# A change to a kernel

A Trainium2 kernel in raw Bass. Each change is traced through the code before it is run; then its result is given, and at the end why.

## The inputs

The reference program's inputs, by name, type and shape:

~~~text
x: float32 [6250, 256]
src: int32 [106250]
dst: int32 [106250]
L0_gnn_W: float32 [256, 256]
L0_gnn_att_src: float32 [4, 64]
L0_gnn_att_dst: float32 [4, 64]
L0_gnn_bias: float32 [256]
L0_ffn_gamma: float32 [256]
L0_ffn_beta: float32 [256]
L0_ffn_Wr: float32 [256, 8]
L0_ffn_br: float32 [8]
L0_ffn_W1: float32 [8, 256, 512]
L0_ffn_b1: float32 [8, 512]
L0_ffn_W2: float32 [8, 512, 256]
L0_ffn_b2: float32 [8, 256]
L1_gnn_W_in: float32 [256, 256]
L1_gnn_b_in: float32 [256]
L1_gnn_W_agg: float32 [3, 256, 256]
L1_gnn_W_self: float32 [3, 256, 256]
L1_gnn_b_hid: float32 [3, 256]
L1_gnn_W_out: float32 [256, 256]
L1_gnn_b_out: float32 [256]
L1_ffn_gate_w: float32 [256, 8]
L1_ffn_gate_b: float32 [8]
L1_ffn_w1: float32 [8, 256, 1024]
L1_ffn_b1: float32 [8, 1024]
L1_ffn_w2: float32 [8, 1024, 256]
L1_ffn_b2: float32 [8, 256]
~~~

## The kernel

This version passes the check below. Parts that the changes do not touch are left out, as marked.

~~~python
import numpy as np
import concourse.bass as bass
from concourse import mybir
from contextlib import ExitStack
F32 = mybir.dt.float32
F32R = mybir.dt.float32r
BF16 = mybir.dt.bfloat16
I32 = mybir.dt.int32
U32 = mybir.dt.uint32
U8 = mybir.dt.uint8
ALU = mybir.AluOpType
ACT = mybir.ActivationFunctionType
AX = mybir.AxisListType
P = 128
# ... lines 15 to 28 left out
U, R = 4, 4
# ... lines 30 to 45 left out
BJ = 7
BP = -(-(-(-E // P)) // BJ)
# ... lines 48 to 54 left out
GB = 16
# ... lines 56 to 80 left out
def setup(g):
    nc = g.nc
    with Stage(g.nc) as s:
# ... lines 84 to 86 left out
        def _(dve):
            dve.memset(g.X[:, NT - 1, :], 0.0)
            dve.memset(g.ones[:, :], 1.0)
            dve.memset(g.ident[:, :], 0.0).then_inc(built, 1)
        @block.gpsimd
        def _(pool):
# ... lines 93 to 95 left out
            pool.affine_select(out=g.ident[:, :], in_=g.ident[:, :], compare_op=ALU.not_equal, fill=1.0,
# ... lines 97 to 99 left out
            pool.affine_select(out=g.upto[:, :], in_=g.ones[:, :], compare_op=ALU.is_ge, fill=0.0,
                               base=0, pattern=[[1, P]], channel_multiplier=-1)
def edge_blocks(g, again=False):
# ... lines 103 to 105 left out
    with Stage(nc) as s:
# ... lines 107 to 113 left out
        before = sb("before", [BP, 1], I32)
# ... lines 115 to 119 left out
        n, upto, start = sb("n", [BP, BJ]), sb("upto", [BP, BJ]), sb("start", [BP, BJ])
# ... lines 121 to 129 left out
        ps = s.enter_context(nc.psum_tensor("ea_ps" if again else "eb_ps", [P, 8, 512], F32))
# ... lines 131 to 169 left out
        def _(dve):
# ... lines 171 to 173 left out
            with needed(dve):
# ... lines 175 to 196 left out
                link(dve.tensor_tensor_scan(upto[:, :], n[:, :], n[:, :], 0.0, ALU.add, ALU.bypass))
                dve.sem_inc(counted, 1)
                link(dve.tensor_tensor(start[:, :], upto[:, :], n[:, :], ALU.subtract))
# ... lines 200 to 230 left out
        def _(pe):
            with needed(pe):
# ... lines 233 to 235 left out
                nc.tensor.matmul(ps[0:BP, 0, 0:1], g.before[0:BP, 0:BP], upto[:, BJ - 1:BJ], start=True, stop=True).then_inc(prefixed, 1)
# ... lines 237 to 248 left out
                for w in range(2):
                    for c in range(CP):
                        ins = nc.tensor.transpose(ps[:, 4 + 2 * w + c // 4, (c % 4) * P:(c % 4 + 1) * P], ends[:, c, w, :], g.ident[:, :])
# ... lines 252 to 278 left out
        ps = s.enter_context(nc.psum_tensor("rs_ps", [P, 2, 512], F32))
# ... lines 280 to 379 left out
        self.engine, self.sem, self.per, self.base, self.i, self.m = engine, sem, per, 0, 0, 0
# ... lines 381 to 390 left out
class NodeStage:
    def __init__(self, g, name, s, slices, cols, weights, bias, ln=0, fill=None, turn=None,
# ... lines 393 to 398 left out
        stored = [s.semaphore(f"{name}_stored{u}") for u in range(G)] if store else None
# ... lines 400 to 403 left out
        ps = s.enter_context(nc.psum_tensor(f"{name}_ps", [P, G, 512], F32))
# ... lines 405 to 513 left out
        def _(pe):
            with where(pe):
# ... lines 516 to 518 left out
                def body(i, first):
                    for u in range(G):
# ... lines 521 to 523 left out
                        for k in range(slices):
                            ins = nc.tensor.transpose(ps[0:width, u, k * P:(k + 1) * P], rows[:, u, k * width:(k + 1) * width], g.ident[:, :])
# ... lines 526 to 543 left out
def att_weights(g):
    nc = g.nc
    with Stage(g.nc) as s:
# ... lines 547 to 558 left out
        ps = s.enter_context(nc.psum_tensor("att_ps", [P, 6, 512], F32))
# ... lines 560 to 600 left out
        def _(pe):
            pe.wait_ge(loaded, 16 * (1 + 2 * HEADS))
            for c in range(KD):
                for k in range(KD):
                    ins = nc.tensor.transpose(ps[:, c, k * P:(k + 1) * P], w[:, k, c * P:(c + 1) * P], g.ident[:, :])
# ... lines 606 to 613 left out
            for c in range(KD):
                for k in range(KD):
                    ins = nc.tensor.transpose(ps[:, 3 + c, k * P:(k + 1) * P], w1[:, k, c * P:(c + 1) * P], g.ident[:, :])
# ... lines 617 to 620 left out
                for c in range(KD):
                    nc.tensor.matmul(ps[:, 3 + k, :], wt1[:, c, k * P:(k + 1) * P], both(c), start=c == 0, stop=c == KD - 1)
            for c in range(KD):
                ins = nc.tensor.matmul(ps[0:1, 5, :], b1[:, c:c + 1], both(c), start=c == 0, stop=c == KD - 1)
            ins.then_inc(product1, 1)
def gat_rows(g, halves):
    with Stage(g.nc) as s:
        out = s.enter_context(g.nc.sbuf_tensor("gr_out", [P, G, WROW], F32))
        def setup_dve(dve, w, ready):
            dve.memset(out[:, :, D + HEADS:D + HEADS + 1], 1.0)
            dve.memset(out[:, :, D + HEADS + 1:WROW], 0.0)
            dve.tensor_copy(w[:, :, D:D + 2 * HEADS], g.wa[:, :, :]).then_inc(ready, 1)
        def finish(act, u, t, i, first, ps):
            act.copy(out[:, u, 0:D + HEADS], ps[:, 0:D + HEADS])
            return act.copy(tile_at(halves, t), ps[:, D:D + 2 * HEADS])
        NodeStage(g, "gr", s, KD, D + 2 * HEADS, [(0, KD, g.inp["L0_gnn_W"])], None, ln=1, finish=finish,
                  setup_dve=setup_dve, store=Store((tiles_of(g.gtable), lambda u: out[:, u, :])))
def tile_registers(engine, g, name):
    return [engine.alloc_register(f"{name}{k}") for k in range(U)]
def load_tiles(engine, regs, tile_of, n, per=U):
    engine.load(regs, tile_of[0:1, bass.ds(n * per, len(regs))])
    return [engine.snap(r, min_val=0, max_val=NT - 1) for r in regs]
class Links:
    def __init__(self, engine, sem, per):
        self.engine, self.sem, self.per, self.base, self.k = engine, sem, per, 0, 0
    def group(self, n):
        self.base, self.k = self.per * n, 0
    def mark(self, instruction):
        self.k += 1
        instruction.then_inc(self.sem, 1)
        return self.k
    def need(self, k):
        self.engine.wait_ge(self.sem, self.base + k)
def from_first(engine, sem, value):
    if not isinstance(value, int) or value > 0:
        engine.wait_ge(sem, value)
def written_out(step, tail):
    for n in range(tail):
        step(n, n % RING, lambda off, n=n: (n + off) // RING)
def gat_sum(g, halves, acc, top, own):
    nc = g.nc
    H1 = HEADS + 1
    GH = GB * H1
    SB = GB // U
    with Stage(nc) as s:
        (idx_ready, oh_ready, oh_turned, oht_ready, sc_ready, sc_turned, parts_ready, parts_turned, es_ready,
         cm_ready, cm_taken, maxed, m_ready, r_ready, rescaled, spread, sp_taken, arg_ready, exp_ready,
         by_dve, by_act, ohf_ready, product, added, chain, chain2, begun) = sems(
            nc, s, "gs", "idx_ready oh_ready oh_turned oht_ready sc_ready sc_turned parts_ready parts_turned es_ready "
            "cm_ready cm_taken maxed m_ready r_ready rescaled spread sp_taken arg_ready exp_ready "
            "by_dve by_act ohf_ready product added chain chain2 begun")
        zero_ready, zeroed = sems(nc, s, "gs", "zero_ready zeroed")
        landed = sems(nc, s, "gs", "landed0 landed1 landed2")
        neg_in = sems(nc, s, "gs", "neg_in0 neg_in1 neg_in2")
        sb = lambda n, sh, d=F32: s.enter_context(nc.sbuf_tensor("gs_" + n, sh, d))
        rows = sb("rows", [P, RING, GB, WROW])
        idx = sb("idx", [P, RING, GB], U32)
        oh = sb("oh", [P, RING, GB, P], BF16)
        oht = sb("oht", [P, GB, P], BF16)
        ohf = sb("ohf", [P, 2, U, P])
        iota = sb("iota", [P, P], BF16)
        ident = sb("ident", [P, P], BF16)
        neg = sb("neg", [GH, RING, P + 1], BF16)
        sc = sb("sc", [P, H1, GB])
        run, last = sb("run", [GH, P]), sb("last", [GH, P])
        parts = sb("parts", [GH, 3, P], BF16)
        es = sb("es", [P, 3 * GH], BF16)
        cm, pen, cmx = sb("cm", [P, GB, H1]), sb("pen", [P, GB]), sb("cmx", [P, GB, HEADS])
        mx = sb("mx", [P, 2, NT, HEADS])
        raised = sb("raised", [P, NT, HEADS])
        tab = sb("tab", [P, NT, 3, 2 * HEADS], BF16)
        was, fall, scale = sb("was", [P, HEADS]), sb("fall", [P, HEADS]), sb("scale", [P, HEADS])
        sp8 = sb("sp8", [P, GB, 2 * HEADS])
        arg = sb("arg", [P, GB, HEADS])
        zero = sb("zero", [P, D])
        edges_in, padded, keyed, bad_chain = sems(nc, s, "gs", "edges_in padded keyed bad_chain")
        ends = [sb(f"ends{i}", [P, EXT], I32) for i in range(2)]
        same = sb("same", [P, HALO + SC1], BF16)
        key = g.place[:, :].bitcast(F32)
        ahead, behind = (ends[1][:, :].bitcast(BF16)[:, k * SC1:(k + 1) * SC1] for k in range(2))
# ... lines 701 to 706 stand in the diff
            written_out(body, GROUPS)
        def iterations(engine, step):
            written_out(step, GROUPS + 3)
        def within(n, lo, hi):
            return not isinstance(n, int) or lo <= n <= hi
        def slot_row(z, sl):
            return rows[:, (z + (sl >= 8)) % RING, (sl + 8) % GB, :]
        @block.sync
        def _(sp):
            def body(n, z, third):
                if not isinstance(n, int) or n >= RING:
                    sp.wait_ge(parts_ready, n - RING + 1)
                for h in range(H1):
                    sp.dma_start(neg[h * GB:(h + 1) * GB, z, :], g.neg[bass.ds(n * GB, GB), :]).then_inc(neg_in[z], 16)
                if n == 0:
                    sp.wait_ge(zero_ready, 1)
                if n < NT:
                    sp.dma_start(g.adj[n * P:(n + 1) * P, 0:NP].rearrange("p (a c) -> p a c", c=TG),
                                 zero[:, :].bitcast(U8)[:, None, 0:TG].broadcast_to([P, NG, TG])).then_inc(zeroed, 16)
                if n < 3:
                    q = BLOCKS0 * B0 // 3
                    sp.dma_start(g.slots0[n * q:(n + 1) * q, :].rearrange("(p t) d -> p t d", p=P),
                                 zero[:, None, :].broadcast_to([P, q // P, D])).then_inc(zeroed, 16)
            sp.wait_ge(padded, 2)
            for a, name in zip(ends, ("src", "dst")):
                v = g.inp[name]
                lines = lambda first, n: v[first:first + n * SC1].rearrange("(p c) -> p c", c=SC1)
                cells = lambda first, n: v[first:first + n].rearrange("(a c) -> a c", a=1)
                sp.dma_start(a[0:P - 1, HALO:HALO + SC1], lines(0, P - 1)).then_inc(edges_in, 16)
                sp.dma_start(a[P - 1:P, HALO:HALO + TAIL], cells((P - 1) * SC1, TAIL)).then_inc(edges_in, 16)
                sp.dma_start(a[1:P - 1, 0:HALO], lines(SC1 - HALO, P - 2)[:, 0:HALO]).then_inc(edges_in, 16)
                sp.dma_start(a[P - 1:P, 0:HALO], cells((P - 1) * SC1 - HALO, HALO)).then_inc(edges_in, 16)
                sp.dma_start(a[0:P - 2, HALO + SC1:EXT], lines(SC1, P - 2)[:, 0:HALO]).then_inc(edges_in, 16)
                sp.dma_start(a[P - 2:P - 1, HALO + SC1:EXT], cells((P - 1) * SC1, HALO)).then_inc(edges_in, 16)
            groups(sp, body)
            sp.wait_ge(zeroed, 16 * (NT + 3))
        @block.gpsimd
        def _(pool):
            pool.memset(zero[:, :], 0.0).then_inc(zero_ready, 1)
            pool.iota(ends[1][:, :], [[1, EXT]], base=0, channel_multiplier=0).then_inc(padded, 1)
            def body(n, z, third):
                pool.wait_ge(idx_ready, n + 1)
                for q in range(SB):
                    from_first(pool, product, (n - RING) * GB + U * (q + 1))
                    pool.sem_inc(g.settled, 1)
                    for k in range(q * U, (q + 1) * U):
                        pool.indirect_dma_start(rows[:, z, k, :], None, g.gtable,
                                                bass.IndirectOffsetOnAxis(idx[:, z, k:k + 1], 0)).then_inc(landed[z], 16)
            groups(pool, body)
        @block.scalar
        def _(act):
            def indices(n, z):
                act.copy(idx[:, z, :], g.idx0[:, bass.ds(n * GB, GB)]).then_inc(idx_ready, 1)
            def step(m, z, third):
                b, c, d = within(m, 1, GROUPS), within(m, 2, GROUPS + 1), within(m, 3, GROUPS + 2)
                G1, S = m - 1, m - 2
                if isinstance(m, int) and m == 0:
                    indices(0, 0)
                for sl in range(GB):
                    if sl == 0 and b:
                        act.wait_ge(landed[(z - 1) % RING], 16 * GB * (third(-1) + 1))
                        from_first(act, sc_turned, G1)
                        act.copy(sc[:, :, :], rows[:, (z - 1) % RING, :, D:D + H1].rearrange("p b h -> p h b")).then_inc(sc_ready, 1)
                    if sl == 1 and c:
                        act.wait_ge(m_ready, S + 1)
                        act.activation(scale[:, :], fall[:, :], ACT.Exp).then_inc(r_ready, 1)
                    if sl == 2 and within(m, 0, GROUPS - 2):
                        indices(m + 1, (z + 1) % RING)
                    if sl == 6 and b:
                        act.wait_ge(parts_turned, G1 + 1)
                        from_first(act, cm_ready, G1)
                        act.copy(es[:, :], pst[:, 1, 0:3 * GH]).then_inc(es_ready, 1)
                    if sl == 7 and c:
                        act.wait_ge(arg_ready, S + 1)
                        act.activation(rows[:, (z - 2) % RING, :, D:D + HEADS], arg[:, :, :], ACT.Exp).then_inc(exp_ready, 1)
                    if sl in (9, 11, 13, 15) and b:
                        q = (sl - 9) // 2
                        act.wait_ge(oh_turned, SB * G1 + q + 1)
                        if q == 0:
                            from_first(act, spread, G1)
                        act.copy(oht[:, q * U:(q + 1) * U, :].rearrange("p k c -> p (k c)"), pst[:, 0, 0:U * P]).then_inc(oht_ready, 1)
                    if not (d if sl < 8 else c):
                        continue
                    ch = GB * m - 40 + sl
                    if sl % U == 0:
                        batch = SB * m - 10 + sl // U
                        act.wait_ge(oh_ready, batch + 1)
                        from_first(act, product, U * batch - U)
                        k0 = (sl + 8) % GB
                        act.copy(ohf[:, (sl // U) % 2], oh[:, (z + (sl >= 8)) % RING, k0:k0 + U, :]).then_inc(ohf_ready, 1)
                    if sl == 8:
                        act.wait_ge(exp_ready, S + 1)
                    row = slot_row(z, sl)
                    for hd in (2, 3):
                        ins = act.activation(row[:, hd * HD:(hd + 1) * HD], row[:, hd * HD:(hd + 1) * HD], ACT.Copy,
                                             scale=row[:, D + hd:D + hd + 1])
                    ins.then_inc(by_act, 1)
            iterations(act, step)
        @block.tensor
# ... lines 806 to 811 stand in the diff
                for sl in range(GB):
                    if sl == 1 and b:
                        pe.wait_ge(sc_ready, G1 + 1)
                        from_first(pe, cm_taken, G1)
                        pe.sem_inc(g.settled, 1)
                        nc.tensor.transpose(ps[0:GH, MID, 0:P], sc[:, :, :].rearrange("p h b -> p (h b)"), g.ident[:, :]).then_inc(sc_turned, 1)
                    if sl < SB and c:
                        ts = load_tiles(pe, regs, g.tile_of[0], SB * S + sl)
                        pe.wait_ge(oht_ready, SB * S + sl + 1)
                        if sl == 0:
                            pe.wait_ge(m_ready, S + 1)
                            from_first(pe, sp_taken, S)
                        for k in range(U):
                            kk = sl * U + k
                            ins = nc.tensor.matmul(ps[:, SPR, kk * 24:(kk + 1) * 24], oht[:, kk, :],
                                                   tab[:, bass.ds(ts[k], 1), :, :].rearrange("p t a c -> p (t a c)"), start=True, stop=True)
                        if sl == SB - 1:
                            ins.then_inc(spread, 1)
                    if sl == 4 and b:
                        pe.wait_ge(parts_ready, G1 + 1)
                        from_first(pe, es_ready, G1)
                        pe.sem_inc(g.settled, 1)
                        for a in range(3):
                            ins = nc.tensor.transpose(pst[:, 1, a * GH:(a + 1) * GH], parts[:, a, :], ident[0:GH, 0:GH])
                        ins.then_inc(parts_turned, 1)
                    if sl in (6, 7) and b:
                        if sl == 6:
                            pe.wait_ge(es_ready, G1 + 1)
                        for q in ((0, 1), (2, 3))[sl - 6]:
                            pe.wait_ge(oh_ready, SB * G1 + q + 1)
                            for k in range(q * U, (q + 1) * U):
                                ins = nc.tensor.matmul(ps[:, MID, k * 15:(k + 1) * 15], oh[:, (z - 1) % RING, k, :],
                                                       es[:, :].rearrange("p (w b) -> p b w", b=GB)[:, k, :], start=True, stop=True)
                        if sl == 7:
                            ins.then_inc(cm_ready, 1)
                    if sl in (7, 9, 11, 13) and b:
                        q = (sl - 7) // 2
                        from_first(pe, oht_ready, SB * G1 + q)
                        pe.sem_inc(g.settled, 1)
                        for k in range(U):
                            ins = nc.tensor.transpose(pst[:, 0, k * P:(k + 1) * P], oh[:, (z - 1) % RING, q * U + k, :], ident[:, :])
                        ins.then_inc(oh_turned, 1)
                    if not (d if sl < 8 else c):
# ... lines 855 to 860 stand in the diff
                    from_first(pe, added, ch - 3)
                    nc.tensor.matmul(ps[:, sl % U, 0:D + HEADS], ohf[:, (sl // U) % 2, sl % U, :],
                                     slot_row(z, sl)[:, 0:D + HEADS], start=True, stop=True).then_inc(product, 1)
            iterations(pe, step)
        @block.vector
        def _(dve):
            regs = [tile_registers(dve, g, f"gs_tile{w}") for w in range(2)]
            one = [dve.alloc_register("gs_first")]
            v = halves[:, :, HEADS:2 * HEADS]
            mine = slice(HALO, HALO + SC1)
            made = Links(dve, keyed, 0)
            dve.memset(ends[0][:, :], PITCH - 1).then_inc(padded, 1)
            made.need(made.mark(dve.memset(key[:, 0:1], 0.0)))
            def keys():
                dve.wait_ge(edges_in, 192)
                made.need(made.mark(dve.tensor_tensor(key[:, 1:EXT], ends[1][:, 1:EXT], ends[1][:, 0:EXT - 1], ALU.not_equal)))
                made.need(made.mark(dve.tensor_tensor_scan(key, key, key, 0.0, ALU.add, ALU.max)))
                made.need(made.mark(dve.scalar_tensor_tensor(key, key, float(PITCH), ends[0][:, :], ALU.mult, ALU.add)))
                made.need(made.mark(dve.tensor_tensor(same[:, 0:SC1], ends[1][:, mine], ends[1][:, 2 * HALO:EXT], ALU.is_equal)))
                made.need(made.mark(dve.tensor_reduce(g.bad[:, :], same[:, 0:SC1], AX.X, ALU.add)))
                dve.tensor_tensor(g.bad[0:1, :], g.bad[0:1, :], g.unsorted[:, :], ALU.add)
                made.need(made.mark(dve.tensor_scalar(ends[1][:, :], ends[1][:, :], 13, None, ALU.logical_shift_left)))
                made.need(made.mark(dve.tensor_tensor(ends[0][:, :], ends[0][:, :], ends[1][:, :], ALU.bitwise_or)))
                dve.memset(ahead, 0.0)
                made.need(made.mark(dve.memset(behind, 0.0)))
            def compared(k):
                made.mark(dve.tensor_tensor(same[:, :], key[:, 0:HALO + SC1], key[:, k:HALO + SC1 + k], ALU.is_equal))
            def counted(k):
                made.need(made.k)
                dve.tensor_tensor(ahead, ahead, same[:, mine], ALU.add)
                made.mark(dve.tensor_tensor(behind, behind, same[:, HALO - k:HALO - k + SC1], ALU.add))
            def addressed():
                dve.tensor_scalar(g.place[:, 0:SC1], ends[0][:, mine], 0, None, ALU.bitwise_or)
                made.need(made.mark(dve.tensor_scalar(same[:, 0:SC1], behind, 0.0, None, ALU.is_le)))
                dve.scalar_tensor_tensor(g.value[:, :], ahead, 1.0, same[:, 0:SC1], ALU.add, ALU.mult)
            s0 = Links(dve, begun, 0)
            dve.tensor_copy(ident[:, :], g.ident[:, :])
            dve.tensor_copy(iota[:, :], g.iota[:, :])
            for w in range(2):
                dve.tensor_copy(mx[:, w], halves[:, :, 0:HEADS])
            dve.tensor_copy(tab[:, :, 0, 0:HEADS], v)
            s0.need(s0.mark(dve.tensor_tensor(raised[:, :, :], halves[:, :, 0:HEADS], v, ALU.add)))
            dve.scalar_tensor_tensor(own[:, :, :], raised[:, :, :], SLOPE, raised[:, :, :], ALU.mult, ALU.max)
            s0.need(s0.mark(dve.scalar_tensor_tensor(top[:, :, :], raised[:, :, :], SLOPE, raised[:, :, :], ALU.mult, ALU.max)))
            s0.need(s0.mark(dve.tensor_tensor(raised[:, :, :], v, tab[:, :, 0, 0:HEADS], ALU.subtract)))
            s0.need(s0.mark(dve.tensor_copy(tab[:, :, 1, 0:HEADS], raised[:, :, :])))
            dve.tensor_tensor(tab[:, :, 2, 0:HEADS], raised[:, :, :], tab[:, :, 1, 0:HEADS], ALU.subtract)
            s0.need(s0.mark(dve.memset(acc[:, :, :], 0.0)))
            lb, lc = Links(dve, chain, 14), Links(dve, chain2, 4)
            def step(m, z, third):
                b, c, d = within(m, 1, GROUPS), within(m, 2, GROUPS + 1), within(m, 3, GROUPS + 2)
                G1, S = m - 1, m - 2
                if b:
                    lb.group(G1)
                if c:
                    lc.group(S)
                spv = ps[:, SPR, 0:GB * 24].rearrange("p (k a h) -> p k h a", a=3, h=2 * HEADS)
                cmv = ps[:, MID, 0:GB * 15].rearrange("p (k a h) -> p k h a", a=3, h=H1)
                def raise_max(k, t):
                    from_first(dve, maxed, GB * G1 + k - 1)
                    a = tile_at(mx[:, k % 2], t)
                    dve.tensor_tensor(a, a, cmx[:, k, :], ALU.max).then_inc(maxed, 1)
                for sl in range(GB):
                    if sl == 12 and m == 2:
                        keys()
                    if 0 < m - 2 < HALO:
                        if sl == 6:
                            made.need(made.k)
                            compared(m - 2)
                        if sl == 12:
                            counted(m - 2)
                    if sl == 12 and m - 2 == HALO:
                        made.need(made.k)
                        addressed()
                    if sl < SB and b:
                        from_first(dve, ohf_ready, SB * (G1 - RING) + sl + 1)
                        dve.tensor_tensor(oh[:, (z - 1) % RING, sl * U:(sl + 1) * U, :], iota[:, None, :].broadcast_to([P, U, P]),
                                          g.loc0[:, bass.ds(GB * G1 + sl * U, U)].unsqueeze(2).broadcast_to([P, U, P]),
                                          ALU.is_equal).then_inc(oh_ready, 1)
                    if sl == 1 and b:
                        dve.wait_ge(sc_turned, G1 + 1)
                        dve.wait_ge(neg_in[(z - 1) % RING], 16 * H1 * (third(-1) + 1))
                        k_run = lb.mark(dve.tensor_tensor_scan(run[:, :], neg[:, (z - 1) % RING, 0:P], ps[0:GH, MID, 0:P], 0.0, ALU.add, ALU.max))
                    if sl == 2 and b:
                        lb.need(k_run)
                        from_first(dve, parts_turned, G1)
# ... lines 947 to 985 left out
                    if sl == 15 and b:
                        lb.need(k_up)
                        lb.need(lb.mark(dve.scalar_tensor_tensor(top[:, :, :], raised[:, :, :], SLOPE, raised[:, :, :], ALU.mult, ALU.max)))
                        from_first(dve, spread, G1)
                        k_p = lb.mark(dve.tensor_copy(tab[:, :, 0, HEADS:2 * HEADS], top[:, :, :]))
                        t0 = load_tiles(dve, one, g.tile_of[0], GB * G1, 1)[0]
                        from_first(dve, r_ready, G1)
# ... lines 993 to 1007 left out
                    if d if sl < 10 else c:
                        ch = GB * m - 42 + sl
                        if sl == 0:
                            adds = [None, None] + load_tiles(dve, regs[0][2:], g.tile_of[0], ch, 1)
                        if sl % U == 2:
                            adds = load_tiles(dve, regs[0], g.tile_of[0], ch, 1)
                        t = adds[(sl + 2) % U]
                        if sl == 10:
                            dve.wait_ge(r_ready, S + 1)
                            from_first(dve, added, GB * S)
# ... lines 1018 to 1022 left out
                        dve.wait_ge(product, ch + 1)
                        from_first(dve, added, ch)
                        a = tile_at(acc, t)
                        dve.tensor_tensor(a, a, ps[:, (sl - 2) % U, 0:D + HEADS], ALU.add).then_inc(added, 1)
# ... lines 1027 to 1039 left out
        ps = s.enter_context(nc.psum_tensor("gf_ps", [P, 1, 512], F32))
# ... lines 1041 to 1140 left out
def moe0_pick(g, logits, share, part, put, expert):
    nc = g.nc
    with Stage(nc) as s:
# ... lines 1144 to 1147 left out
        both, tot, carry = v.new([P, NT, NE]), v.new([P, NT, NE]), v.new([P, NT, NE])
# ... lines 1149 to 1152 left out
        ps = s.enter_context(nc.psum_tensor("mp_ps", [P, 2, 512], F32))
# ... lines 1154 to 1164 left out
        def _(pe):
            pe.wait_ge(both_ready, 1)
            flat = both[:, :, :].rearrange("p t e -> p (t e)")
            nc.tensor.matmul(ps[:, 0, 0:L], g.upto[:, :], flat, start=True, stop=True)
# ... lines 1169 to 1237 left out
def moe0(g, expert):
# ... lines 1239 to 1242 left out
    with Stage(nc) as s:
# ... lines 1244 to 1247 left out
        stored = [s.semaphore(f"m0_stored{i}") for i in range(RW)]
# ... lines 1249 to 1256 left out
        ps = s.enter_context(nc.psum_tensor("m0_ps", [P, 8, 512], F32))
# ... lines 1258 to 1301 left out
        def _(pe):
            def turn(b):
# ... lines 1304 to 1306 left out
                for k in range(KD):
                    for u in range(HT):
                        ins = nc.tensor.transpose(ps[:, TURN, k * B0 + u * P:k * B0 + (u + 1) * P],
                                                  rows[:, b % RW, u, k * P:(k + 1) * P], g.ident[:, :])
# ... lines 1311 to 1375 left out
def moe0_add(g, part, put):
    nc = g.nc
    RW = 3
    with Stage(nc) as s:
        added, = sems(nc, s, "ma", "added")
# ... lines 1381 to 1384 left out
        def _(pool):
            for i in range(NG):
                if i >= RW:
                    pool.wait_ge(added, 2 * G * (i - RW + 1))
# ... lines 1389 to 1393 left out
        def _(dve):
            for i in range(NG):
                dve.wait_ge(landed[i % RW], 32 * G * (i // RW + 1))
                for k in range(2):
                    if k:
                        dve.wait_ge(added, 2 * G * i + G)
                    for u in range(G):
                        t = G * i + u
                        dve.scalar_tensor_tensor(g.X[:, t, :], got[:, i % RW, u, k, :], part[:, k, t:t + 1], g.X[:, t, :],
                                                 ALU.mult, ALU.add).then_inc(added, 1)
# ... lines 1404 to 1421 left out
def layer_rows(g):
    nc = g.nc
    with Stage(nc) as s:
        loaded, steps, sd_in, sd_out, rows_ready, turned, xt_ready, product, summed = sems(
            nc, s, "gj", "loaded steps sd_in sd_out rows_ready turned xt_ready product summed")
        stored = [s.semaphore(f"gj_stored{u}") for u in range(G)]
# ... lines 1428 to 1431 left out
        both = sb("both", [P, G, 2 * D])
        ps = s.enter_context(nc.psum_tensor("gj_ps", [P, G, 512], F32))
# ... lines 1434 to 1498 left out
        def _(pe):
            pe.wait_ge(loaded, 32)
            for i in range(NG):
                for u in range(G):
# ... lines 1503 to 1505 left out
                    for k in range(KD):
                        ins = nc.tensor.transpose(ps[:, u, k * P:(k + 1) * P], rows[:, u, k * P:(k + 1) * P], g.ident[:, :])
# ... lines 1508 to 1513 left out
def gnn_layers(g):
# ... lines 1515 to 1526 left out
    with Stage(nc) as s:
# ... lines 1528 to 1545 left out
        ps = s.enter_context(nc.psum_tensor("gl_ps", [P, 8, 512], F32))
# ... lines 1547 to 1553 left out
        def upto(n):
            layer, i = divmod(n, NW)
            return layer * NT + FIRST[i] + WIDTHS[i]
        def bank(n, u):
# ... lines 1558 to 1632 left out
        def _(pe):
            def sum_of(n, j):
                for r, t, u in tiles(n):
                    ins = nc.tensor.matmul(ps[:, bank(n, u), :], wide[:, (NT * n + j) % WR, u * P:(u + 1) * P], hp[:, j, :],
                                           start=j == 0, stop=j == NT - 1)
                ins.then_inc(a_done, 1)
            def turn(n, r, u):
                pe.wait_ge(evac, r + 1)
                for k in range(KD):
                    ins = nc.tensor.transpose(ps[:, bank(n, u), k * P:(k + 1) * P], hn[:, r % HR, k * P:(k + 1) * P], g.ident[:, :])
                ins.then_inc(turned, 1)
            def times(n, r, u):
                pe.wait_ge(w_in[n // NW], 48)
                pe.wait_ge(ht_ready, r + 1)
                for k in range(KD):
                    ins = nc.tensor.matmul(ps[:, bank(n, u), :], ht[:, r % 2, k, :], w[:, k].rearrange("p a c -> p (a c)"),
                                           start=k == 0, stop=k == KD - 1)
                ins.then_inc(product, 1)
            def degree(n):
                pe.wait_ge(cs_done, NT * (n + 1))
                if n:
                    pe.wait_ge(own, upto(n - 1))
                    pe.wait_ge(low, upto(n - 1))
                for r, t, u in tiles(n):
                    ins = nc.tensor.matmul(ps[:, bank(n + 1, 0), u:u + 1], cs[:, u * P:(u + 1) * P], g.ones[:, 0:1],
                                           start=True, stop=True)
                ins.then_inc(deg_ready, 1)
            for n in range(PASSES):
# ... lines 1661 to 1664 left out
                if n >= 2:
                    if n - 2 < (L - 1) * NW:
                        pe.wait_ge(own, upto(n - 2))
                        pe.wait_ge(low, upto(n - 2))
                    else:
                        pe.wait_ge(evac, upto(n - 2))
# ... lines 1671 to 1690 left out
        def _(act):
            def turned_back(n, r, u):
# ... lines 1693 to 1695 left out
                act.activation(ht[:, r % 2].rearrange("p k c -> p (k c)"), ps[:, bank(n, u), 0:D], ACT.Relu).then_inc(ht_ready, 1)
            def high_part(n, r, u):
# ... lines 1698 to 1700 left out
                act.copy(parts[:, r % 2, 0, :], ps[:, bank(n, u), 0:D]).then_inc(high, 1)
# ... lines 1702 to 1719 left out
        def _(dve):
# ... lines 1721 to 1730 left out
            def inverse(n):
# ... lines 1732 to 1734 left out
                dve.tensor_scalar(mine, ps[:, bank(n + 1, 0), 0:WIDTHS[i]], 1.0, None, ALU.max).then_inc(inv_step, 1)
                dve.wait_ge(inv_step, n + 1)
                dve.reciprocal(mine, mine).then_inc(inv_ready, 1)
            def scaled(n, r, t, u):
# ... lines 1739 to 1749 left out
                dve.scalar_tensor_tensor(h, ps[:, bank(n, u), 0:D], inv[:, t:t + 1], own_rows[:, r % HR, :],
                                         ALU.mult, ALU.add).then_inc(half, 1)
                dve.wait_ge(half, r + 1)
                dve.scalar_tensor_tensor(h, ps[:, bank(n, u), D:2 * D], inv[:, t:t + 1], h,
                                         ALU.mult, ALU.add).then_inc(evac, 1)
            def next_own(n, r, u):
# ... lines 1756 to 1758 left out
                dve.tensor_tensor(parts[:, r % 2, 2, :].bitcast(F32), ps[:, bank(n, u), D:2 * D], b[:, :], ALU.add).then_inc(own, 1)
                dve.tensor_tensor(parts[:, r % 2, 1, :], ps[:, bank(n, u), 0:D], parts[:, r % 2, 0, :].bitcast(F32),
# ... lines 1761 to 1799 left out
    def arrived(self, engine, i, h, late=0):
        engine.wait_ge(self.landed[(h - late) % R], 16 * U * (i + (h - late) // R + 1))
def general_edges(g):
    nc = g.nc
    with Stage(g.nc) as s:
# ... lines 1805 to 1822 left out
        ps = s.enter_context(nc.psum_tensor("ps_ge", [P, 8, 512], F32))
# ... lines 1824 to 1881 left out
        def _(pe):
            with irregular(pe, g):
# ... lines 1884 to 1888 left out
                nc.tensor.matmul(ps[0:NT, 3, 0:1], g.upto[0:NT, 0:NT], colf[:, :], start=True, stop=True).then_inc(cumc_ready, 1)
# ... lines 1890 to 1914 left out
def general_sum(g, layer, acc):
    nc = g.nc
    W = D + 1
    with Stage(nc) as s:
        oh_ready, product, added, ready, one, loaded, h_ready, h_turned, ht_ready, h_product, h_kept = sems(
            nc, s, f"g{layer}", "oh_ready product added ready one loaded h_ready h_turned ht_ready h_product h_kept")
# ... lines 1921 to 1924 left out
        ps = s.enter_context(nc.psum_tensor(f"g{layer}_ps", [P, 8, 512], F32))
# ... lines 1926 to 1953 left out
        def _(pe):
            with irregular(pe, g):
                pe.wait_ge(one, 1)
                pe.wait_ge(loaded, 32)
                def body(i, first, own):
                    for h in range(R):
                        n = R * i + h
                        if own and h == 1:
                            pe.wait_ge(h_ready, i + 1)
                            for k in range(KD):
                                ins = nc.tensor.transpose(ps[:, HT, k * P:(k + 1) * P], hrow[:, k * P:(k + 1) * P], g.ident[:, :])
# ... lines 1965 to 1973 left out
                        for k in range(U):
                            pe.wait_ge(oh_ready, U * n + k + 1)
                            if not (first and h == 0):
                                pe.wait_ge(added, (n - 1) * U + k + 1)
# ... lines 1978 to 1981 left out
        def _(dve):
            with irregular(dve, g):
# ... lines 1984 to 1997 left out
                def step(n, h, known):
# ... lines 1999 to 2002 left out
                    def add_sum(k):
                        if known(1):
                            dve.wait_ge(product, (n - 1) * U + k + 1)
                            if known(2) or k:
                                dve.wait_ge(added, (n - 1) * U + k)
                            a = tile_at(acc, ts[k])
                            dve.tensor_tensor(a, a, ps[:, k, 0:W], ALU.add).then_inc(added, 1)
# ... lines 2010 to 2066 left out
def moe1_pick(g, logits, prob, put, get):
    nc = g.nc
    with Stage(nc) as s:
# ... lines 2070 to 2075 left out
        ps = s.enter_context(nc.psum_tensor("np_ps", [P, 2, 512], F32))
# ... lines 2077 to 2086 left out
        def _(pe):
            pe.wait_ge(oh_ready, 1)
            flat = oh[:, :, :].rearrange("p t e -> p (t e)")
            nc.tensor.matmul(ps[:, 0, 0:L], g.upto[:, :], flat, start=True, stop=True)
# ... lines 2091 to 2141 left out
def moe1(g):
# ... lines 2143 to 2146 left out
    with Stage(nc) as s:
# ... lines 2148 to 2158 left out
        ps = s.enter_context(nc.psum_tensor("n1_ps", [P, 8, 512], F32))
# ... lines 2160 to 2193 left out
        def _(pe):
            pe.wait_ge(small, 32)
            def body(i, e2, first):
                e = 2 * i + e2
                pe.wait_ge(loaded[e2], 48 * (i + 1))
                for st in range(ST):
# ... lines 2200 to 2203 left out
                    for k in range(KD):
                        ins = nc.tensor.transpose(ps[:, st % 4, k * P:(k + 1) * P], rows[:, e2, st, k * P:(k + 1) * P], g.ident[:, :])
# ... lines 2206 to 2260 left out
def moe1_add(g, prob, get):
# ... lines 2262 to 2264 left out
    with Stage(nc) as s:
        scaled, chain, signed, alt_ready, taken, added, stored = sems(
            nc, s, "na", "scaled chain signed alt_ready taken added stored")
# ... lines 2268 to 2282 left out
        def _(act):
            for i in range(NG):
# ... lines 2285 to 2291 left out
                if i:
                    act.wait_ge(added, i)
                act.activation(alt[:, :, :], sign[:, :, :], ACT.Copy, scale=-INF).then_inc(alt_ready, 1)
        @block.vector
        def _(dve):
            for i in range(NG):
# ... lines 2298 to 2309 left out
                dve.tensor_tensor(x, x, alt[:, :, :], ALU.add).then_inc(added, 1)
        @block.sync
        def _(sp):
            for i in range(NG):
                sp.wait_ge(added, i + 1)
# ... lines 2315 to 2319 left out
def kernel_body(nc, inputs, out):
    g = Ctx(nc, inputs, out)
    with ExitStack() as s:
# ... lines 2323 to 2328 left out
        g.ones, g.ident, g.iota = sb("ones", [P, P]), sb("ident", [P, P]), sb("iota", [P, P])
        g.before, g.upto = sb("before", [P, P]), sb("upto", [P, P])
# ... lines 2331 to 2423 left out
~~~

## The check

Each version is built for the chip and then run in the instruction-level simulator with its race detector on. The run must end, and the outputs must be finite and agree with the reference within bounds. A version can fail by a data race, a semaphore race, a deadlock, NaN or inf, wrong values, a read of memory that it has not written, or a refusal by the build. The simulator fills memory that was never written with NaN and refuses most reads of bytes that still belong to an earlier tile. The race detector takes semaphore waits and drains, with what follows from them, as order. Queue order serves between TensorE's matmuls and transposes, except in the row-tile case below; on another engine it does not order a compute instruction's write after an earlier compute instruction's read, whatever the distance. It also counts as data races, when nothing orders them, two engines on one PSUM bank and 32-partition quadrant, reads included; two matmuls from different row tiles of one tiling mode into one bank and quadrant; and two Pool instructions in which different Q7 cores both read or both write the same 16 partitions, the cores being counted from each operand's start partition. A wait on an engine's compute instruction covers its earlier compute instructions. Most reads of SBUF or PSUM bytes last written under another tensor's name are refused, padding included.

## Change 1, to the kernel above

~~~diff
--- before.py
+++ after.py
@@ -701,6 +701,7 @@
         ps = s.enter_context(nc.psum_tensor("gs_ps", [P, 6, 512], F32))
         pst = s.enter_context(nc.psum_tensor("gs_pst", [P, 2, 1024], BF16))
         MID, SPR = 4, 5
+        FREE, FILL = 256, 4
         block = s.enter_context(nc.Block())
         LASTG = GROUPS - 1
         def groups(engine, body):
@@ -806,6 +807,9 @@
         def _(pe):
             regs = tile_registers(pe, g, "gs_ptile")
             pe.wait_ge(begun, 5)
+            def keep_busy():
+                for _ in range(FILL):
+                    nc.tensor.matmul(ps[:, MID, FREE:FREE + P], g.ident[:, :], g.upto[:, :], start=True, stop=True)
             def step(m, z, third):
                 b, c, d = within(m, 1, GROUPS), within(m, 2, GROUPS + 1), within(m, 3, GROUPS + 2)
                 G1, S = m - 1, m - 2
@@ -855,6 +859,7 @@
                         continue
                     ch = GB * m - 40 + sl
                     if sl % U == 0:
+                        keep_busy()
                         pe.wait_ge(ohf_ready, SB * m - 10 + sl // U + 1)
                         pe.wait_ge(by_dve, SB * m - 10 + sl // U + 1)
                     pe.wait_ge(by_act, ch + 1)
~~~

### Trace

1. The diff, hunk by hunk.
- Hunk 1 adds the constants `FREE, FILL = 256, 4`. No allocation changes.
- Hunk 2 defines `keep_busy()`: four fp32 matmuls, `g.ident` times `g.upto`, into `ps[:, MID, 256:384]` (bank 4 of `gs_ps`, all 128 partitions), `start=True, stop=True`, with no wait and no increment.
- Hunk 3 calls it on TensorE at `sl % U == 0` (sl = 0, 4, 8, 12), after the `continue` and before `pe.wait_ge(ohf_ready, ...)`.

2. Legality and shapes. Both operands are `[P, P]` SBUF tiles, made by the same `sb` call form as `g.ones`. The output is 128 fp32 columns, bytes 1024 to 1535 of a 2 KiB bank. `moe0_pick` uses `g.upto` as a matmul operand as well. The output fits one bank and is a PSUM destination, so the printed operands give the build nothing to refuse.

3. Were the inputs written? `setup` fills `g.ident` by memset and `affine_select`, and `g.upto` by `affine_select` over `[:, :]`, both under these names in an earlier stage. The boundary code of `Stage` is left out. Both tiles are complete in the printed lines.

4. Do the bytes overlap live data in bank MID? The score transpose writes `ps[0:GH, MID, 0:P]`, columns 0 to 127. The maxima matmuls write `k * 15:(k + 1) * 15` for k up to 15, columns 0 to 239. Columns 256 to 383 are disjoint from both and nothing printed reads them.

5. Does `start=True` damage a sum? The Trainium skill, page "PSUM — Partial Sum Buffer", states that such a matmul clears the written-bits of the whole bank on its quadrants and leaves the data. The printed writers of MID are single matmuls with `start=True, stop=True` and one transpose; no group stays open across instructions. The values survive.

6. When does the call run? `d` needs m ≥ 3 for sl < 8 and `c` needs m ≥ 2 for sl ≥ 8. The first calls are m = 2, sl = 8 and 12; from m = 3 all four slots call it. At m = GROUPS + 2 only sl = 0 and 4 do, and `b` is false there.

7. Who else touches bank 4? VectorE, at `sl == 1 and b`: `dve.tensor_tensor_scan(run[:, :], neg[...], ps[0:GH, MID, 0:P], ...)`. With H1 = 5 (15 columns are 3 × H1), GH = 80, so quadrants 0 to 2. VectorE also has `cmv`, a view of `ps[:, MID, 0:240]`; its reading line, and the increments of `cm_taken` and `parts_ready`, lie in lines 947 to 985, left out. The same skill page states that two engines on one bank and quadrant collide even at different addresses, so each filler must be ordered against these reads.

8. The scan against sl = 0 and sl = 4, at m = 3 (G1 = 2). The sl = 0 fillers precede the sl = 1 transpose that increments `sc_turned` to 3, and the scan waits for `sc_turned` ≥ 3; a wait on an engine's compute instruction covers its earlier compute instructions. At sl = 4 TensorE waits `parts_ready` ≥ 3 before the fillers; `run` feeds a chain through `lb.need(k_run)`, and the link to `parts_ready` is unseen. No fault is shown here.

9. The `cmv` read against sl = 8, at m = 2 (G1 = 1). At sl = 7 TensorE finishes the maxima matmuls and `ins.then_inc(cm_ready, 1)` brings the count to 2, which hands bank 4 to its reader. The wait that returns the bank is `from_first(pe, cm_taken, G1)`, met for this group only at sl = 1 of m = 3 (`cm_taken` ≥ 2). Between the increment and the sl = 8 fillers TensorE executes `from_first(pe, oht_ready, 4)`, four transposes into `pst`, and no product because `d` is false. `oht_ready` = 4 was reached by ScalarE at m = 1, sl = 15, before `cm_ready` reached 2. Since the read of group 1 follows `cm_ready` = 2, no wait before the fillers can cover it. In the other direction, `cm_ready` sits on an instruction earlier than the fillers, so it does not cover them. The fillers write all four quadrants of bank 4 inside the interval in which VectorE holds it, unordered either way.

10. Middle trips, m = 5. Before sl = 8 the sl = 7 product adds waits on `by_act` ≥ 48 and `added` ≥ 44. These come before VectorE's read could be guaranteed: `added` = 44 is VectorE's slot 5 (ch = 43), and `by_act` = 48 is ScalarE's slot 7. The conflict repeats each trip through m = GROUPS.

11. Semaphores. No increment, wait or count changes, so no deadlock or semaphore race arises. The `g.settled` increments keep their neighbours.

12. Weighing. Build, initialisation and values close in steps 2 to 5. The open fault is the TensorE write to bank 4 at m = 2, sl = 8, against VectorE's read of the maxima, in the interval from `cm_ready` to `cm_taken`. The missing order does not depend on the schedule. The reading line itself is unseen, but the printed view and both semaphores bound it. The forecast is a PSUM bank conflict reported as a data race.

Verdict before the run: it fails with a data race (chance of passing: 6 in 100).

### Result

The version failed with a data race.

~~~text
PsumBankConflict: PSUM bank conflict (core 0): DVE READ(gs_ps) and the earlier PE WRITE(gs_ps) both use PSUM bank 4, partitions 0-31, and nothing orders them: the earlier instruction is PE instruction #373 and engine DVE is only synchronized with PE instructions through #365.
Prior Instruction I-9054 :  PE Matmult out=[dt.float32@gs_ps_set+2304:[[3072, 128], [1, 128]]] in=[dt.float32@upto_set:[[128, 128], [1, 128]], dt.float32@ident_set:[[128, 128], [1, 128]]] start_tensor_calc=True stop_tensor_calc=True tile_size=(128, 128) tile_position=(0, 0) 
Current Instruction I-24544 : DVE TensorReduce wait:S[gs_cm_ready]>=2 out=[dt.float32@gs_cm_set:[[80, 128], [1, 80]]] in=[dt.float32@gs_ps_set+2048:[[3072, 128], [15, 16], [1, 5], [5, 3]]] op=AluOpType.add axis=AxisListType.X  update:S[gs_chain]++1
~~~

## Trying a fix

Step 9 found this: the `TensorReduce` waiting `gs_cm_ready` >= 2 covers PE only through #365, and filler #373 writes bank 4 at element 2304. Fillers need a bank TensorE holds: bank 0, the next product's target, once `added` reaches `ch - 3`; a `cm_taken` wait rests on unseen lines.

~~~diff
--- before.py
+++ after.py
@@ -810,5 +810,5 @@
             def keep_busy():
                 for _ in range(FILL):
-                    nc.tensor.matmul(ps[:, MID, FREE:FREE + P], g.ident[:, :], g.upto[:, :], start=True, stop=True)
+                    nc.tensor.matmul(ps[:, 0, FREE:FREE + P], g.ident[:, :], g.upto[:, :], start=True, stop=True)
             def step(m, z, third):
                 b, c, d = within(m, 1, GROUPS), within(m, 2, GROUPS + 1), within(m, 3, GROUPS + 2)
@@ -860,4 +860,5 @@
                     ch = GB * m - 40 + sl
                     if sl % U == 0:
+                        from_first(pe, added, ch - 3)
                         keep_busy()
                         pe.wait_ge(ohf_ready, SB * m - 10 + sl // U + 1)
~~~

At `sl % U == 0` the product uses bank 0. `added` >= `ch - 3` covers VectorE's read of product `ch - 4`; its next read waits for a product issued after the fillers, whose `start=True` overwrites its own columns. The same wait already stood before that product with no TensorE increment between, so no deadlock is added. The small risk is an unseen user of bank 0 in the left-out lines. Chance of passing: 93 in 100.

The patched version passed the check.

The pass confirms that the fillers in bank 0, behind `added` at `ch - 3`, close the fault without a deadlock; it was not run on a chip. The patch cures the fault and keeps all four call slots. The two edits were not tested apart. It gives up the fillers' overlap with the wait for `added`; they still precede the waits for `ohf_ready`, `by_dve` and `by_act`.

## Why change 1 failed

The Trainium skill, "PSUM — Partial Sum Buffer", gives the deciding rule: two engines on one bank and quadrant collide even at disjoint columns. In the passing kernel the next write to MID stood behind `from_first(pe, cm_taken, G1)`.

A chip would be harmed when the two overlap: that page reports status 1004 and wrong data for colliding reads (not run here).

The trace in hindsight. The forecast was right, for the real cause. Step 9 decided it. Steps 7 and 9 rested on the left-out line that reads `cmv`; the message confirms a DVE `TensorReduce` as that reader, and its output of 80 columns confirms H1 = 5. Step 3 rested on the unseen `Stage` boundary; the patched version reads the same two tiles and passes. The patched version's fillers do not test step 8's link from the scan to `parts_ready`, since they do not write MID. Step 10's repeat on later trips is not run.

To carry over. When an access is added to unused columns of a PSUM bank, find the interval in which another engine holds that bank on a quadrant that the access touches, from the increment that hands it over to the wait that returns it, and check every call against that interval. Disjoint columns of one bank and quadrant give no protection.
